# A change to a kernel

A Trainium2 kernel in raw Bass. Each change is traced through the code before it is run; then its result is given, and at the end why.

## The inputs

From the reference program:

~~~python
kernel_name = 'mk_early_fusion_d1_tok_img768_r4_aaea8b'
~~~

The reference program's inputs, by name, type and shape:

~~~text
x: float32 [8, 3, 96, 96]
txt: float32 [8, 128, 192]
L0_tok_proj_w: float32 [192, 768]
L0_tok_proj_b: float32 [192]
L0_tok_pos_embed: float32 [1, 36, 192]
L0_attn_e: float32 [2, 512, 192]
L0_attn_p: float32 [2, 512, 192]
L0_attn_ln_w: float32 [192]
L0_attn_W_qk: float32 [12, 192]
L0_attn_W_o: float32 [192, 2304]
L0_attn_wte: float32 [50257, 192]
L0_ffn_ln_w: float32 [192]
L0_ffn_w_router: float32 [192, 16]
L0_ffn_wi: float32 [16, 192, 768]
L0_ffn_wo: float32 [16, 768, 192]
~~~

## The kernel

This version passes the check below. Parts that the changes do not touch are left out, as marked.

~~~python
import numpy as np
import concourse.bass as bass
from concourse import mybir
from contextlib import ExitStack
NBATCH, SEQ, EMB, HEADS = 8, 164, 192, 12
IMG = 36
EF = 2 * IMG
SA = 128
SB = SEQ - SA
EC = 96
E0, E1 = 128, EMB - 128
HB = 3
# ... lines 13 to 16 left out
SLOTS = NBATCH + NBT
# ... lines 18 to 21 left out
NSLOT = 4
VOCAB = 50257
WR = 14
# ... lines 25 to 47 left out
GROUPS = [(0, 8), (8, 9), (9, 10), (10, 11)]
STAGE = [(0, 9), (9, SLOTS)]
def program(nc, patches, projw, projb, pos, txtA, txtB, txtBp, wqk, lnw, lnc, wte, wo_attn,
# ... lines 51 to 57 left out
    with ctx:
# ... lines 59 to 62 left out
        def sem(name):
            return ctx.enter_context(nc.semaphore(name))
# ... lines 65 to 70 left out
        H = sb("H", [128, SLOTS, EMB])
        hB = sb("hB", [SB, NBATCH, EMB])
# ... lines 73 to 76 left out
        wr_sb = sb("wr_sb", [EC, 2, EXP])
        rstd = sb("rstd", [128, 2, NBATCH])
        nmr = sb("nmr", [128, 2, NBATCH])
# ... lines 80 to 82 left out
        zT = sb("zT", [EC, 2, SEQ])
        w2 = sb("w2", [EC, 2, HEADS])
        Awf = sb("AwA", [128, 2 * HEADS * SA])
        AwA, AwB = Awf[0:EC, :].rearrange("p (k h s) -> p k h s", k=2, h=HEADS), sb("AwB", [EC, 2, HEADS, SB])
        PA, PB = sb("PA", [128, HEADS, SA]), sb("PB", [HB * SB, NG, SEQ])
        PTA = [sb(f"PTA{x}", [128, HEADS, SA], f32r) for x in "HL"]
        PTB0, PTB1 = ([sb(f"PTB{i}{x}", [128, HEADS, SB], f32r) for x in "HL"] for i in range(2))
        negmax, lsum, rn = sb("negmax", [128, 16]), sb("lsum", [128, 16]), sb("rn", [128, 16])
        rinv = sb("rinv", [128, 16])
        oTA, oTB = sb("oTA", [128, WCH, SA]), sb("oTB", [128, WCH, NBATCH * SB])
        wbuf = sb("wbuf", [128, WBUF * WR * EMB])
        wchunk = [wbuf[:, i * WR * EMB:(i + 1) * WR * EMB] for i in range(WBUF)]
        WIN, WON = 2 * FC * 128, FC * EMB
        wx = [sb(f"wx{q}", [128, WIN + WON]) for q in range(NSLOT)]
        wi_sb = [w[0:EC, 0:WIN].rearrange("p (k c m) -> p k c m", k=2, c=FC) for w in wx]
        wo_x = [w[:, WIN:WIN + WON].rearrange("p (c e) -> p c e", c=FC) for w in wx]
        wtail = sb("wtail", [WTAIL, EMB])
        plain = wx[0][:, :]
        psums = wx[1][:, 0:WPLAIN * EMB]
# ... lines 102 to 111 stand in the diff
        nT = wbuf[0:EC, 0:2 * SLOTS * 128].rearrange("p (k n) -> p k n", k=2)
        pay = sb("pay", [128, SLOTS, DW])
        payf = pay[:, :, :].rearrange("p j w -> p (j w)")
        mat32 = payf[:, 0:NMAT * 128]
        norm, base = pay[:, :, D_X:D_X + EMB], pay[:, :, D_BASE:D_BASE + EMB]
        drow = H[:, :, :]
        xb = [Awf[0:T, q * DW:(q + 1) * DW] for q in range(XBUF)]
        ysb = [paf[0:T, p * EMB:(p + 1) * EMB] for p in range(2)]
        yrow = [sb(f"yrow{p}", [T, 1], i32) for p in range(2)]
        xT = paf[0:EC, 2 * EMB:2 * EMB + 2 * T].rearrange("p (k n) -> p k n", k=2)
        hT = Awf[:, XBUF * DW:XBUF * DW + FC * T].rearrange("p (c n) -> p c n", c=FC)
        fst = sb("fst", [128, SLOTS, 6])
        fmv = sb("fmv", [128, SLOTS, 2])
        var = sb("var", [128, 2, SLOTS])
        rsq, nwt = sb("rsq", [128, 2, SLOTS]), sb("nwt", [128, 2, SLOTS])
# ... lines 127 to 142 left out
        ln96, one = sb("ln96", [EC, 2]), sb("one", [128, 1])
# ... lines 144 to 146 left out
        bS = [pb("bS0"), pb("bS1")]
        bT = [pb("bT0"), pb("bT1")]
        bO = [pb("bO0"), pb("bO1")]
        bE = pb("bE")
        bJ = pb("bJ")
        cst_in, cst2_in, mat_in, pat_in, txt_in, hb_in, pos_in, w_in, late_in, wo_in = (sem(n) for n in
            ("cst_in", "cst2_in", "mat_in", "pat_in", "txt_in", "hb_in", "pos_in", "w_in", "late_in", "wo_in"))
        wte_in = [sem(f"wte_in{i}") for i in range(WBUF)]
        wte_first = sem("wte_first")
        plain_in, plain_used = sem("plain_in"), sem("plain_used")
        wtail_in, wte_added, dve_step, pool_step = (sem(n) for n in ("wtail_in", "wte_added", "dve_step", "pool_step"))
        emb_ready, embT_ready, tok_ready, tok_added = (sem(n) for n in ("emb_ready", "embT_ready", "tok_ready", "tok_added"))
        z_ready, v_ready, aw_ready, aw0_ready, awB0_ready = (sem(n) for n in ("z_ready", "v_ready", "aw_ready", "aw0_ready", "awB0_ready"))
        ws_ready = sem("ws_ready")
        bf_ready, mat_ready = sem("bf_ready"), sem("mat_ready")
        score_ready, max_ready, exp_ready, rn_ready, p_ready = (sem(n) for n in
            ("score_ready", "max_ready", "exp_ready", "rn_ready", "p_ready"))
        t_ready, t_used = sem("t_ready"), sem("t_used")
        o_ready, o_used, e_ready, e_used = (sem(n) for n in ("o_ready", "o_used", "e_ready", "e_used"))
        j_ready, j_used, jb_ready = sem("j_ready"), sem("j_used"), sem("jb_ready")
        acc_ready, avg_sum, avg_ready, c_ready, c_used = (sem(n) for n in ("acc_ready", "avg_sum", "avg_ready", "c_ready", "c_used"))
        tl_used, vl_ready, vz_ready = (sem(n) for n in ("tl_used", "vl_ready", "vz_ready"))
        rinv_ready, w2_ready = sem("rinv_ready"), sem("w2_ready")
        var_ready, pow_ready, basepar_ready, base_ready = (sem(n) for n in ("var_ready", "pow_ready", "basepar_ready", "base_ready"))
        norm_ready, nT_sum, nT_ready, lg_ready, le_ready, lx_ready = (sem(n) for n in
            ("norm_ready", "nT_sum", "nT_ready", "lg_ready", "le_ready", "lx_ready"))
        oh_ready, rank_ready, kp_ready, grank_ready, pos_ready, tab_ready = (sem(n) for n in
            ("oh_ready", "rank_ready", "kp_ready", "grank_ready", "pos_ready", "tab_ready"))
        jb_used, hc_ready = sem("jb_used"), sem("hc_ready")
        be_ready, be_row = sem("be_ready"), sem("be_row")
        ohz_ready, zero_ready, zero_done, scattered = sem("ohz_ready"), sem("zero_ready"), sem("zero_done"), sem("scattered")
        wi_in, wox_in = ([sem(f"{n}{p}") for p in range(NSLOT)] for n in ("wi_in", "wox_in"))
        x_in = [sem(f"x_in{q}") for q in range(XBUF)]
        xT_sum, xT_ready = sem("xT_sum"), sem("xT_ready")
        h0_sum, h1_sum, h0_ready, h1_ready, y_sum, y_ready = (sem(n) for n in
            ("h0_sum", "h1_sum", "h0_ready", "h1_ready", "y_sum", "y_ready"))
        y_out = [sem(f"y_out{p}") for p in range(2)]
        drop_ready, drop_out, pool_seq, ones_ready = (sem(n) for n in ("drop_ready", "drop_out", "pool_seq", "ones_ready"))
        even_stored, odd_stored = sem("even_stored"), sem("odd_stored")
        def is0(b):
            return isinstance(b, int) and b == 0
# ... lines 188 to 204 left out
        def pt_round(q, x, bank):
            if q < 3:
                return PTA[x][:, 4 * q:4 * q + 4, :], bank[:, 0:4 * SA].rearrange("p (h s) -> p h s", h=4)
            if q == 3:
                return PTB0[x][:, :, :], bank[:, 0:HEADS * SB].rearrange("p (h s) -> p h s", h=HEADS)
            return PTB1[x][0:SB, :, :], bank[0:SB, 0:HEADS * SB].rearrange("p (h s) -> p h s", h=HEADS)
        def o_round(b, g):
            if g < 3:
                return oTA[:, 4 * g:4 * g + 4, :], bO[g % 2][:, 0:4 * SA].rearrange("p (h s) -> p h s", h=4)
            return oTB[:, 0:HEADS, ds(b * SB, SB)], bO[1][:, 0:HEADS * SB].rearrange("p (h s) -> p h s", h=HEADS)
        def e_round(b, g):
            if g < 3:
                return oTA[:, HEADS + 2 * g:HEADS + 2 * g + 2, :], bE[:, 0:2 * SA].rearrange("p (h s) -> p h s", h=2)
            return oTB[:, HEADS:WCH, ds(b * SB, SB)], bE[:, 0:6 * SB].rearrange("p (h s) -> p h s", h=6)
# ... lines 219 to 223 left out
        BANK = (1, 0, 0, 1, 0)
# ... lines 225 to 229 left out
        def _(sp):
            def plain_loads(sp):
                for n in range(WPLAIN):
                    if n:
                        sp.wait_ge(plain_used, 4 * n)
# ... lines 235 to 245 stand in the diff
            sp.dma_start(H[0:BP, NBATCH:SLOTS, :], txtBp).then_inc(late_in, 16)
            sp.dma_start(cst2[:], cst2_d[:, 0:C_MAT]).then_inc(cst2_in, 16)
            sp.dma_start(wtail[:], wte[VOCAB - WTAIL:VOCAB, :]).then_inc(wtail_in, 16)
            sp.dma_start(mat32, cst2_d[:, C_MAT:NCST2]).then_inc(mat_in, 16)
            plain_loads(sp)
            for w in wte_in:
                sp.wait_ge(w, 16 * ((WCHUNKS - WPLAIN) // WBUF - 1))
            sp.wait_ge(zero_ready, 1)
            for n in range(XROWS // (ZB * T)):
                sp.dma_start(xd[n * ZB * T:(n + 1) * ZB * T, :].rearrange("(p n) e -> p n e", n=ZB),
                             zeros[0:T, :].unsqueeze(1).to_broadcast([T, ZB, DW])).then_inc(zero_done, 16)
            def weights(e, q):
                sp.dma_start(wi_sb[q], wi[ds(e, 1)].rearrange("x p k c m -> (x p) k c m")).then_inc(wi_in[q], 16)
                sp.dma_start(wo_x[q], wo[ds(e, 1)].rearrange("x p c e -> (x p) c e")).then_inc(wox_in[q], 16)
            for q in range(2, NSLOT):
                weights(q, q)
            sp.wait_ge(acc_ready, 1)
            for q in range(2):
                weights(q, q)
            sp.wait_ge(scattered, 16 * SLOTS)
            for q in range(XBUF - 1):
                rows(sp, q, q)
            nb = count_blocks(sp)
            def block_loads(i, q, extra):
                b = i * XBUF + q
                if extra:
                    with sp.If(b + NSLOT < nb):
                        e = sp.value_load(beI[0:1, ds(b + NSLOT - EXP, 1)], min_val=0, max_val=EXP - 1)
                        sp.wait_ge(y_sum, b + 1)
                        weights(e, q)
                else:
                    sp.wait_ge(y_sum, b + 1)
# ... lines 278 to 285 left out
            with sp.If(EXP < nb):
                block_loads(EXP // XBUF - 1, XBUF - 1, True)
                with sp.Fori(EXP // XBUF, (MAXB + XBUF - 1) // XBUF) as i:
                    for q in range(XBUF):
                        with sp.If(i * XBUF + q + 1 < nb):
                            block_loads(i, q, True)
            sp.wait_ge(y_out[0], (nb + 1) // 2 * 16)
            sp.sem_inc(even_stored, 1)
            sp.wait_ge(y_out[1], nb // 2 * 16)
            sp.sem_inc(odd_stored, 1)
            sp.wait_ge(drop_out, 16 * SLOTS)
        @block.gpsimd
        def _(pool):
# ... lines 299 to 310 left out
            pool.wait_ge(pool_step, 2)
            nc.gpsimd.memset(zeros[:, D_ROW:D_ROW + 1], float(BIG)).then_inc(zero_ready, 1)
            def rsqrt(y, x, k):
# ... lines 314 to 320 stand in the diff
                    hs, ss, dst = (slice(4 * g, 4 * g + 4), slice(0, SA), AwA) if g < 3 else (slice(0, HEADS), slice(SA, SEQ), AwB)
                    for k in ks:
                        o = dst[:, k, hs, :]
                        nc.gpsimd.tensor_tensor(o, zT[:, k, ss].unsqueeze(1).to_broadcast(list(o.shape)),
                                                w2[:, k, hs].unsqueeze(2).to_broadcast(list(o.shape)),
                                                ALU.mult).then_inc(aw_ready, 1)
            def add_wte(c, s, before):
                if is0(before):
# ... lines 329 to 332 left out
                pool.dma_start(wchunk[s], wv[:, ds(c, 1), :].rearrange("p c x -> p (c x)"), accum_op=ALU.add,
                               max_dma_last_dim=WR * EMB * 4 // 2).then_inc(wte_in[s], 16)
            def add_wte_nth(i, r):
                add_wte(6 * i + r + WBUF, r % 2, 3 * i + r // 2)
            def normalise(b, rounds=range(SPR)):
                for r in rounds:
                    pool.wait_ge(rn_ready, SPR * b + r + 1)
                    if r < 3:
                        t, q = PA[:, 4 * r:4 * r + 4, :], rn[:, 4 * r:4 * r + 4]
                    else:
                        q0 = 2 * (r - 3)
# ... lines 344 to 357 stand in the diff
                    if r is not None and k < 3:
                        add_wte_nth(i, r + k)
                    if k == 0:
                        weigh(b + 1, t_before(b, "z") + 1, (0, 1), (0, 1))
                    elif k == 1:
                        weigh(b + 1, t_before(b, "z") + 1, (0, 1), (2,))
# ... lines 364 to 366 left out
                    elif k == 2:
                        normalise(b + 1, (1,))
                        weigh(b + 1, t_before(b, "z") + 1, (0, 1), (3,))
# ... lines 370 to 373 left out
            def add_mean():
                pool.wait_ge(c_used, 1)
                pool.wait_ge(j_used, NBATCH - 2)
                nc.gpsimd.tensor_tensor(H[:, 0:NBATCH, :], H[:, 0:NBATCH, :], cN[:, :].unsqueeze(1).to_broadcast([128, NBATCH, EMB]),
# ... lines 378 to 384 stand in the diff
            iteration(NBATCH - 2, 0, None)
            normalise(LAST, range(3, SPR))
            for g in range(1, len(GROUPS)):
# ... lines 388 to 397 left out
            for B, (k0, k1) in enumerate(STAGE):
                pool.wait_ge(pos_ready, B + 1)
                pool.wait_ge(base_ready, k1)
                for j in range(k0, k1):
# ... lines 402 to 409 left out
                pool.sem_inc(pool_seq, 1)
                to_out(ysb[q % 2], yrow[q % 2][:, 0:1], y_out[q % 2])
            for_blocks(pool, nb, block_step)
# ... lines 413 to 419 stand in the diff
                act.dma_start(dst, src).then_inc(w_in, 16)
            for dst, src in ((lncol[:], lnc), (flnb[:], flnw), (wr_sb[:], wrt)):
                act.dma_start(dst, src).then_inc(late_in, 16)
            act.wait_ge(cst_in, 16)
# ... lines 424 to 435 stand in the diff
                                     ACT.Copy).then_inc(t_used, 1)
            def values(b):
                act.wait_ge(z_ready, 2 * (b + 1))
                if not is0(b):
                    act.wait_ge(e_ready, 4 * b)
                for v, z, n in ((vA, zA, 128), (vB, zB, SB)):
                    nc.scalar.activation(v[0][0:n, 0:E0], z[0:n, 0:E0], ACT.Copy)
                    nc.scalar.activation(v[0][0:n, E0 + E1:E0 + 2 * E1], z[0:n, E0:EMB], ACT.Copy).then_inc(v_ready, 1)
            def exps(b, rounds):
                for r in rounds:
                    act.wait_ge(max_ready, SPR * b + r + 1)
                    bank = bS[r % 2]
                    if r < 3:
                        for j in range(4):
                            h = 4 * r + j
                            last = nc.scalar.activation(PA[:, h, :], bank[:, j * SA:(j + 1) * SA], ACT.Exp,
                                                        bias=negmax[:, h:h + 1], accum_out=lsum[:, h:h + 1])
                    else:
                        for j in range(2):
                            q = 2 * (r - 3) + j
                            last = nc.scalar.activation(PB[:, q, :], bank[0:HB * SB, j * SEQ:(j + 1) * SEQ], ACT.Exp,
                                                        bias=negmax[0:HB * SB, 12 + q:13 + q],
                                                        accum_out=lsum[0:HB * SB, 12 + q:13 + q])
                    last.then_inc(exp_ready, 1)
            def t_copy(b, q):
                act.wait_ge(t_ready, t_before(b, q) + 1)
                dst, src = pt_round(q, 0, bT[BANK[q]])
                nc.scalar.activation(dst, src, ACT.Copy).then_inc(t_used, 1)
            def o_copy(b, g):
                act.wait_ge(o_ready, 4 * b + g + 1)
                dst, src = o_round(b, g)
                nc.scalar.activation(dst, src, ACT.Copy, scale=lncol[:, 0:1]).then_inc(o_used, 1)
# ... lines 468 to 488 left out
            act.wait_ge(w2_ready, 1)
            act.wait_ge(t_used, 1)
            for h in range(HEADS):
# ... lines 492 to 497 stand in the diff
            act.wait_ge(late_in, 16 * 4)
            iteration(0)
            iteration(1)
            act.wait_ge(mat_in, 16)
            nc.scalar.activation(mat[:, :, :].rearrange("p m s -> p (m s)"), mat32, ACT.Copy).then_inc(mat_ready, 1)
            with act.Fori(2, LAST) as b:
                iteration(b)
            def bases(g):
                act.wait_ge(basepar_ready, g + 1)
                for k in range(*GROUPS[g]):
                    nc.scalar.activation(base[:, k, :], H[:, ORD[k], :], ACT.Identity, bias=nmb[:, k:k + 1],
                                         scale=rsq1[:, k:k + 1]).then_inc(base_ready, 1)
            def nt_copy(done, k, j0, bank):
                act.wait_ge(nT_sum, done)
                nc.scalar.activation(nT[:, k, j0 * 128:(j0 + 4) * 128], bank[0:EC, 0:512], ACT.Copy).then_inc(nT_ready, 1)
            def nt_slot(done, j, bank):
                act.wait_ge(nT_sum, done)
                nc.scalar.activation(nT[:, :, j * 128:(j + 1) * 128], bank[0:EC, 0:256].rearrange("p (k n) -> p k n", k=2),
                                     ACT.Copy).then_inc(nT_ready, 1)
            def lx_exp(B):
                k0, k1 = STAGE[B]
                act.wait_ge(le_ready, B + 1)
                nc.scalar.activation(lx[:, k0:k1, :], lg[:, k0:k1, :], ACT.Exp).then_inc(lx_ready, 1)
# ... lines 521 to 544 left out
            def hidden(b):
                act.wait_ge(h0_sum, b + 1)
                nc.scalar.activation(hT[:, 0:4, :], bO[0][:, 0:4 * T].rearrange("p (c n) -> p c n", c=4), ACT.Relu).then_inc(h0_ready, 1)
# ... lines 548 to 572 left out
        def _(dve):
            chain = [0]
            def link(ins):
                chain[0] += 1
                ins.then_inc(dve_step, 1)
                dve.wait_ge(dve_step, chain[0])
            def newton(x, y, t):
                link(nc.vector.tensor_tensor(t, y, y, ALU.mult))
                link(nc.vector.tensor_tensor(t, t, x, ALU.mult))
                link(nc.vector.tensor_scalar(t, t, -0.5, 1.5, ALU.mult, ALU.add))
                link(nc.vector.tensor_tensor(y, y, t, ALU.mult))
            nc.vector.memset(ones[:], 1.0).then_inc(ones_ready, 1)
            nc.vector.memset(one[:], 1.0)
            nc.vector.memset(oneX[:], 1.0)
            nc.vector.memset(H[BP:128, NBATCH:SLOTS, :], 0.0).then_inc(ohz_ready, 1)
            link(nc.vector.memset(mv[:, :, :, :].rearrange("p a b c -> p (a b c)"), 1.0))
# ... lines 589 to 611 stand in the diff
                link(last)
                for b in range(b0, b1):
                    last = nc.vector.bn_aggr(mv[:, 0, b, :], st6[:, 0, b, :])
                link(last)
                nc.vector.tensor_scalar(nmr[:, :, b0:b1], mv[:, :, b0:b1, 1], 1.0 + eps, eps * eps, ALU.mult, ALU.add).then_inc(var_ready, 1)
            def factors(b0, b1, k):
                x, y, t = nmr[:, :, b0:b1], rstd[:, :, b0:b1], nwz[:, :, b0:b1]
                dve.wait_ge(pow_ready, k)
# ... lines 620 to 629 stand in the diff
                nc.vector.tensor_scalar(zB[0:SB, :], hB[:, ds(b, 1), :].rearrange("p b e -> p (b e)"), rstd[0:SB, 1, ds(b, 1)],
                                        nmr[0:SB, 1, ds(b, 1)], ALU.mult, ALU.add).then_inc(z_ready, 1)
            def row_max(b, r):
                dve.wait_ge(score_ready, SPR * b + r + 1)
                if r < 3:
                    nc.vector.tensor_reduce(negmax[:, 4 * r:4 * r + 4], bS[r % 2][:, :].rearrange("p (h s) -> p h s", h=4),
                                            X, ALU.max, negate=True).then_inc(max_ready, 1)
                else:
                    q = 12 + 2 * (r - 3)
                    nc.vector.tensor_reduce(negmax[0:HB * SB, q:q + 2], bS[r % 2][0:HB * SB, 0:2 * SEQ].rearrange("p (h s) -> p h s", h=2),
                                            X, ALU.max, negate=True).then_inc(max_ready, 1)
            def row_factor(b, r):
                dve.wait_ge(exp_ready, SPR * b + r + 1)
                n, q0, q1, c = (128, 4 * r, 4 * r + 4, C_NA) if r < 3 else (HB * SB, 6 + 2 * r, 8 + 2 * r, C_NB)
# ... lines 644 to 646 left out
            def t_low(b, q):
                dve.wait_ge(t_used, t_before(b, q) + 1)
                dst, src = pt_round(q, 1, bT[BANK[q]])
                nc.vector.tensor_tensor(dst, src, pt_round(q, 0, bT[0])[0], ALU.subtract).then_inc(tl_used, 1)
# ... lines 651 to 654 left out
            def value_low(b):
                dve.wait_ge(v_ready, 2 * (b + 1))
                for v, z, n in ((vA, zA, 128), (vB, zB, SB)):
# ... lines 658 to 661 left out
            def plain_sum(b, k):
                dve.wait_ge(plain_in, 16 * (b + 1))
                q = slice(k * EMB // 4, (k + 1) * EMB // 4)
                nc.vector.tensor_reduce(psums.rearrange("p (n e) -> p n e", e=EMB)[:, ds(b, 1), q].rearrange("p n e -> p (n e)"),
                                        plain.rearrange("p (r e) -> p e r", e=EMB)[:, q, :], X, ALU.add).then_inc(plain_used, 1)
            def wo_sum(i):
                c = ds(i * WSC, WSC)
                nc.vector.tensor_reduce(ws[:, 0, c], wo_sb[:, 0:HEADS, c].rearrange("p h e -> p e h"), X, ALU.add)
                nc.vector.tensor_reduce(ws[:, 1, c], wo_sb[:, HEADS:WCH, c].rearrange("p h e -> p e h"), X, ALU.add).then_inc(ws_ready, 1)
            def plain_total():
                dve.wait_ge(plain_used, 4 * WPLAIN)
                dve.wait_ge(wtail_in, 16)
                link(nc.vector.tensor_reduce(wsum[:, :], psums.rearrange("p (n e) -> p e n", e=EMB), X, ALU.add))
                link(nc.vector.tensor_tensor(wsum[0:WTAIL, :], wsum[0:WTAIL, :], wtail[:, :], ALU.add))
            def slot_total(s):
                dve.wait_ge(wte_in[s], 16 * ((WCHUNKS - WPLAIN) // WBUF - 1))
                for k in range(2):
                    q = slice(k * EMB // 2, (k + 1) * EMB // 2)
                    last = nc.vector.tensor_reduce(wfold[:, q], wchunk[s].rearrange("p (r e) -> p e r", e=EMB)[:, q, :], X, ALU.add)
                link(last)
                last = nc.vector.tensor_tensor(wsum[:, :], wsum[:, :], wfold[:, :], ALU.add)
# ... lines 683 to 686 left out
            def residual_b(i):
                dve.wait_ge(jb_ready, i + 1)
                j = NBATCH + i
                nc.vector.tensor_tensor(H[0:BP, j, :], JBANK[i][0:BP, 0:EMB], H[0:BP, j, :], ALU.add).then_inc(jb_used, 1)
                dve.wait_ge(jb_used, i + 1)
            def residual(b):
                dve.wait_ge(j_ready, b + 1)
                row = H[:, ds(b, 1), :].rearrange("p b e -> p (b e)")
# ... lines 695 to 703 stand in the diff
                                    w2[:, 0, :].unsqueeze(2).to_broadcast([EC, HEADS, SB]), ALU.mult).then_inc(awB0_ready, 1)
# ... lines 705 to 716 stand in the diff
                row_max(b, 4)
                row_factor(b, 3)
                row_factor(b, 4)
            def iteration(b):
                t_low(b, 0)
                t_low(b, 1)
                b_rows(b)
                e_copy(b, 0)
                t_low(b, 2)
                e_copy(b, 1)
# ... lines 727 to 732 stand in the diff
                t_low(b, 4)
                row_max(b + 1, 1)
                plain_sum(b, 2)
# ... lines 736 to 743 left out
                if not is0(b):
# ... lines 745 to 750 left out
            def mean():
                dve.wait_ge(avg_sum, 1)
                nc.vector.tensor_scalar(avg[:, :], bJ[:, 0:2], 1.0 / VOCAB, None, ALU.mult).then_inc(avg_ready, 1)
            def mean_rows():
                dve.wait_ge(c_ready, 1)
                link(nc.vector.tensor_copy(cS[:, :], bJ[:, 0:EMB]))
                nc.vector.tensor_scalar(cN[:, :], bJ[:, 0:EMB], cst[:, C_NA:C_NA + 1], -1.0, ALU.mult, ALU.mult).then_inc(c_used, 1)
                for i in range(NBT):
                    last = nc.vector.scalar_tensor_tensor(H[:, NBATCH + i, :], cS[:, :], cst[:, C_NBP + i:C_NBP + i + 1],
                                                          H[:, NBATCH + i, :], ALU.mult, ALU.add)
                link(last)
            def row_stats(k0, k1):
                for k in range(k0, k1):
                    last = nc.vector.bn_stats(fst[:, k, :], H[:, ORD[k], :])
                link(last)
            def variance(g):
                k0, k1 = GROUPS[g]
                for k in range(k0, k1):
                    last = nc.vector.bn_aggr(fmv[:, k, :], fst[:, k, :])
                link(last)
                v = fmv[:, k0:k1, 1]
                link(nc.vector.tensor_scalar(var[:, 0, k0:k1], v, 1e-5, None, ALU.add))
# ... lines 773 to 779 stand in the diff
                    last = nc.vector.tensor_scalar(norm[:, k, :], H[:, ORD[k], :], fmv[:, k, 0:1], rsq[:, 1, k:k + 1],
                                                   ALU.subtract, ALU.mult)
                link(last)
            def weighted(g):
                k0, k1 = GROUPS[g]
                nc.vector.tensor_tensor(norm[:, k0:k1, :], norm[:, k0:k1, :],
                                        flnb[:, :].unsqueeze(1).to_broadcast([128, k1 - k0, EMB]), ALU.mult).then_inc(norm_ready, 1)
                link(nc.vector.tensor_scalar(rsq1[:, k0:k1], rsq[:, 0, k0:k1], 1.0, None, ALU.add))
                nc.vector.scalar_tensor_tensor(nmb[:, k0:k1], fmv[:, k0:k1, 0], -1.0, rsq[:, 0, k0:k1], ALU.mult,
# ... lines 789 to 795 left out
            def routed(B):
                (k0, k1), s = STAGE[B], STAGE[B][1] - STAGE[B][0]
                bc = [128, s, EXP]
                dve.wait_ge(lg_ready, B + 1)
                logits = bS[1][:, k0 * EXP:k1 * EXP].rearrange("p (j x) -> p j x", j=s)
                em = cst2[:, C_EM:C_EM + EXP].unsqueeze(1).to_broadcast(bc)
                l, t = part(lg, B), part(l1, B)
                link(nc.vector.tensor_reduce(part(lmax, B), logits, X, ALU.max))
                nc.vector.tensor_tensor(l, logits, part(lmax, B).unsqueeze(2).to_broadcast(bc), ALU.subtract).then_inc(le_ready, 1)
# ... lines 805 to 809 left out
                nc.vector.tensor_tensor(part(oh, B), em, part(lidx, B).unsqueeze(2).to_broadcast(bc), ALU.is_equal).then_inc(oh_ready, 1)
# ... lines 811 to 822 left out
            def place(B):
# ... lines 824 to 837 left out
                if B:
                    link(nc.vector.tensor_tensor(bex[:, :], cum[:, :, :].rearrange("p t x -> p (t x)"),
                                                 cst2[:, C_BI:C_BI + 1].to_broadcast([128, 2 * EXP]), ALU.is_le))
                    nc.vector.tensor_reduce(beC[:, :], bex[:, :], X, ALU.add).then_inc(be_ready, 1)
# ... lines 842 to 856 left out
                nc.vector.tensor_tensor(part(posI, B), part(drop, B), part(posF, B), ALU.add).then_inc(pos_ready, 1)
# ... lines 858 to 936 left out
            nc.vector.tensor_scalar(nbI[:, 0:1], cum[0:1, 1, EXP - 1:EXP], 1.0 / T, EXP + 0.25, ALU.mult, ALU.add).then_inc(tab_ready, 1)
            dve.wait_ge(base_ready, SLOTS)
            for j in range(SLOTS):
                n = 128 if ORD[j] < NBATCH else BP
                nc.vector.scalar_tensor_tensor(drow[0:n, ORD[j], :], norm[0:n, j, :], pay[0:n, j, D_RP:D_RP + 1], base[0:n, j, :], ALU.mult, ALU.add)
            link(nc.vector.scalar_tensor_tensor(dropF[:, :], kept[:, :], float(BIG), pay[:, :, D_ROW], ALU.mult, ALU.add))
            nc.vector.tensor_copy(dropI[:, :], dropF[:, :]).then_inc(drop_ready, 1)
            def xt_copy(b):
                dve.wait_ge(xT_sum, b + 1)
                nc.vector.tensor_copy(xT, bT[1][0:EC, 0:2 * T].rearrange("p (k n) -> p k n", k=2)).then_inc(xT_ready, 1)
            nb = count_blocks(dve)
            xt_copy(0)
            def block_step(i, q):
                b, p = i * XBUF + q, q % 2
                dve.wait_ge(h1_sum, b + 1)
                nc.vector.tensor_scalar(hT[:, 4:6, :], bO[1][:, 0:2 * T].rearrange("p (c n) -> p c n", c=2), 0.0, None,
                                        ALU.max).then_inc(h1_ready, 1)
                xt_copy(b + 1)
                if q >= 2 or not is0(i):
# ... lines 956 to 958 left out
                nc.vector.scalar_tensor_tensor(ysb[p], bE[0:T, 0:EMB], xb[q][:, D_RP:D_RP + 1], xb[q][:, D_BASE:D_BASE + EMB],
                                               ALU.mult, ALU.add).then_inc(y_ready, 1)
            for_blocks(dve, nb, block_step)
        @block.tensor
        def _(pe):
            SPLIT = ((0, 0), (1, 0), (0, 1))
            def mm(o, l, r, start=True, stop=True):
                return nc.tensor.matmul(o, l, r, start=start, stop=stop, skip_group_check=True)
            def stay_warm(bank, n):
# ... lines 968 to 995 stand in the diff
            def z_transpose(b, par):
                pe.wait_ge(z_ready, 2 * (b + 1))
                pe.wait_ge(cst_in, 16)
                for k in range(2):
                    nc.tensor.transpose(bT[par][0:EC, k * SEQ:k * SEQ + SA], zA[:, k * EC:(k + 1) * EC], ident)
                    last = nc.tensor.transpose(bT[par][0:EC, k * SEQ + SA:k * SEQ + SA + 128], zB[:, k * EC:(k + 1) * EC], ident)
                last.then_inc(t_ready, 1)
            def score(b, r, first=False):
                bank = bS[r % 2]
                if is0(b):
                    pe.wait_ge(aw0_ready, min(r + 1, 3))
                    pe.wait_ge(aw_ready, min(r + 1, 4))
                    if r >= 3:
                        pe.wait_ge(awB0_ready, 1)
                else:
                    pe.wait_ge(aw_ready, 8 * b - 4 + min(2 * r + 2, 8))
                if not first:
                    pe.wait_ge(exp_ready, SPR * b + max(r - 1, 0))
                if r < 3:
                    mm(bank[:, :].rearrange("p (h s) -> p h s", h=4), idb[:, :], mask4, True, False)
                    for j in range(4):
                        for k in range(2):
                            last = mm(bank[:, j * SA:(j + 1) * SA], AwA[:, k, 4 * r + j, :], zT[:, k, 0:SA], False, k == 1)
                else:
                    mm(bank[0:HS, 0:2 * SEQ].rearrange("p (h s) -> p h s", h=2), idb[0:HS, 0:HS], mask2, True, False)
                    for j in range(2):
                        q = 2 * (r - 3) + j
                        for k in range(2):
                            last = mm(bank[0:HS, j * SEQ:(j + 1) * SEQ], AwB[:, k, HB * q:HB * (q + 1), :].rearrange("p h s -> p (h s)"), zT[:, k, :], False, k == 1)
                last.then_inc(score_ready, 1)
            def p_transpose(b, q):
# ... lines 1027 to 1034 left out
                bank = bT[BANK[q]]
                if q < 3:
                    for j in range(4):
                        last = nc.tensor.transpose(bank[:, j * SA:(j + 1) * SA], PA[:, 4 * q + j, :], ident)
                else:
                    for g in range(NG):
                        if q == 3:
                            last = nc.tensor.transpose(bank[:, g * HS:(g + 1) * HS], PB[:, g, 0:SA], ident[0:HS, 0:HS])
                        else:
                            last = nc.tensor.transpose(bank[0:SB, g * HS:(g + 1) * HS], PB[:, g, SA:SEQ], ident[0:HS, 0:HS])
                last.then_inc(t_ready, 1)
            def value(b, g):
# ... lines 1047 to 1053 stand in the diff
                elif g > 1:
                    pe.wait_ge(o_used, 4 * b + g - 1)
                pe.wait_ge(tl_used, 5 * b + (g + 1 if g < 3 else 5))
                o = bO[g % 2]
                for i, (x, y) in enumerate(SPLIT):
                    if g < 3:
                        last = mm(o[:, :].rearrange("p (h s) -> p h s", h=4), vA[x][:, 0:E0], PTA[y][:, 4 * g:4 * g + 4, :], i == 0, i == 2)
                    else:
                        oo = o[:, 0:HEADS * SB].rearrange("p (h s) -> p h s", h=HEADS)
                        mm(oo, vA[x][:, 0:E0], PTB0[y][:, :, :], i == 0, False)
                        last = mm(oo, vB[x][:, 0:E0], PTB1[y][:, :, :], False, i == 2)
                last.then_inc(o_ready, 1)
                if g or not is0(b):
                    pe.wait_ge(e_used, 4 * b + g)
                for odd in range(2):
                    part = slice(E0 + (1 - odd) * E1, E0 + (3 - odd) * E1)
                    for i, (x, y) in enumerate(SPLIT):
                        first, final = odd == 0 and i == 0, odd == 1 and i == 2
                        if g < 3:
                            last = mm(bE[:, 0:2 * SA].rearrange("p (h s) -> p h s", h=2), vA[x][:, part],
                                      PTA[y][:, 4 * g + odd:4 * g + 4:2, :], first, final)
                        else:
                            ee = bE[:, 0:6 * SB].rearrange("p (h s) -> p h s", h=6)
                            mm(ee, vA[x][:, part], PTB0[y][:, odd:HEADS:2, :], first, False)
                            last = mm(ee, vB[x][:, part], PTB1[y][:, odd:HEADS:2, :], False, final)
                last.then_inc(e_ready, 1)
            def project(b, c0, c1):
                if c0 == 0:
                    pe.wait_ge(wo_in, 16)
                    if not is0(b):
# ... lines 1084 to 1086 left out
                for c in range(c0, c1):
                    last = mm(bJ[:, 0:EMB], oTA[:, c, :], wo_sb[:, c, :], c == 0, c == WCH - 1)
                if c1 == WCH:
                    last.then_inc(j_ready, 1)
            def b_scores(b):
# ... lines 1092 to 1097 stand in the diff
                    p_transpose(b, 1)
                    score(b, 4)
# ... lines 1100 to 1111 stand in the diff
                mm(bJ[:, 0:1], wsum[:, 0:E0], one[:, :])
                mm(bJ[0:E1, 1:2], wsum[:, E0:EMB], one[:, :])
                mm(bJ[E1:128, 1:2], wsum[:, E0:EMB], one[:, :]).then_inc(avg_sum, 1)
            def mean_projected():
                pe.wait_ge(avg_ready, 1)
                pe.wait_ge(ws_ready, NBATCH - 2)
                for k in range(2):
                    last = mm(bJ[:, 0:EMB], avg[:, k:k + 1].to_broadcast([128, 128]), ws[:, k, :], k == 0, k == 1)
                last.then_inc(c_ready, 1)
            def project_b(i, c0=0, c1=WCH):
# ... lines 1122 to 1127 left out
                for c in range(c0, c1):
                    last = mm(JBANK[i][0:BP, 0:EMB], oTB[:, c, i * BP:(i + 1) * BP], wo_sb[:, c, :], c == 0, c == WCH - 1)
                if c1 == WCH:
                    last.then_inc(jb_ready, 1)
            def iteration(b, final=False):
                start(b)
                if final:
                    project_b(0)
# ... lines 1136 to 1142 stand in the diff
                    pe.wait_ge(jb_used, 2)
                value(b, 0)
                p_transpose(b, 2)
                if final:
# ... lines 1147 to 1150 left out
                score(b + 1, 0)
# ... lines 1152 to 1156 left out
                score(b + 1, 1)
                value(b, 3)
                project(b, 4, 10)
                score(b + 1, 2)
# ... lines 1161 to 1165 left out
            def logits(j0, j1, done):
                pe.wait_ge(nT_ready, done)
                for j in range(j0, j1):
                    for k in range(2):
                        last = mm(bS[1][:, j * EXP:(j + 1) * EXP], nT[:, k, j * 128:(j + 1) * 128], wr_sb[:, k, :], k == 0, k == 1)
# ... lines 1171 to 1252 left out
            mm(bS[0][0:1, 0:MAXB], beC[:, 0:1], ident[:, 0:MAXB]).then_inc(be_row, 1)
# ... lines 1254 to 1261 left out
            def block_step(i, q):
# ... lines 1263 to 1265 left out
                for c in range(FC):
                    bank, cc = (bO[0], c) if c < 4 else (bO[1], c - 4)
# ... lines 1268 to 1348 left out
~~~

## The check

Each version is built for the chip and then run in the instruction-level simulator with its race detector on. The run must end, and the outputs must be finite and agree with the reference within bounds. A version can fail by a data race, a semaphore race, a deadlock, NaN or inf, wrong values, a read of memory that it has not written, or a refusal by the build. The simulator fills memory that was never written with NaN and refuses most reads of bytes that still belong to an earlier tile.

## Change 1, to the kernel above

~~~diff
--- before.py
+++ after.py
@@ -102,10 +102,10 @@
         WSC = EMB // (NBATCH - 2)
         wfold = wx[1][:, WPLAIN * EMB:(WPLAIN + 1) * EMB]
         cS, cN = sb("cS", [128, EMB]), sb("cN", [128, EMB])
-        pat_sb = Awf[:, 0:6 * 288].rearrange("p (k n) -> p k n", k=6)
-        pw_sb = Awf[:, 1728:1728 + 6 * EMB].rearrange("p (k e) -> p k e", k=6)
+        pat_sb = wx[2][:, 0:6 * 288].rearrange("p (k n) -> p k n", k=6)
+        pw_sb = wx[3][:, 0:6 * EMB].rearrange("p (k e) -> p k e", k=6)
         paf = PA[:, :, :].rearrange("p h s -> p (h s)")
-        embT = paf[0:EC, 0:576].rearrange("p (k n) -> p k n", k=2)
+        embT = wx[3][0:EC, 6 * EMB:6 * EMB + 576].rearrange("p (k n) -> p k n", k=2)
         posb, pbb = cS[0:IMG, :], cN[0:IMG, :]
         st6 = sb("st6", [128, 2, NBATCH, 6])
         mv = sb("mv", [128, 2, NBATCH, 2])
@@ -235,11 +235,13 @@
                     sp.dma_start(plain, wv[:, WCHUNKS - WPLAIN + n, :]).then_inc(plain_in, 16)
             sp.dma_start(pw_sb, projw).then_inc(pat_in, 16)
             sp.dma_start(pat_sb, patches).then_inc(pat_in, 16)
-            sp.dma_start(H[IMG:128, 0:NBATCH, :], txtA).then_inc(txt_in, 16)
+            sp.dma_start(hB[:], txtB).then_inc(hb_in, 16)
+            for b in range(0, NBATCH, 2):
+                sp.dma_start(H[IMG:128, b:b + 2, :], txtA[:, b:b + 2, :]).then_inc(txt_in, 16)
             sp.wait_ge(cst_in, 16)
             sp.wait_ge(hb_in, 16)
             sp.wait_ge(pos_in, 32)
-            sp.wait_ge(txt_in, 16)
+            sp.wait_ge(txt_in, 16 * 4)
             sp.dma_start(wo_sb[:, :, :], wo_attn).then_inc(wo_in, 16)
             for s in range(WBUF):
                 sp.dma_start(wchunk[s], wv[:, s, :]).then_inc(wte_first, 16)
@@ -314,7 +316,8 @@
                 pool.wait_ge(var_ready, k)
                 nc.gpsimd.tensor_tensor(y, x, mhalf[0:y.shape[0], 0:x.shape[1] * x.shape[2]].rearrange("p (a b) -> p a b", a=2),
                                         ALU.pow).then_inc(pow_ready, 1)
-            rsqrt(rstd[:, :, 0:2], nmr[:, :, 0:2], 1)
+            for b in range(2):
+                rsqrt(rstd[:, :, b:b + 1], nmr[:, :, b:b + 1], b + 1)
             def weigh(b, n, ks, gs=range(4)):
                 pool.wait_ge(t_used, n)
                 for g in gs:
@@ -344,14 +347,13 @@
                         t, q = PB[:, q0:q0 + 2, :], rn[0:HB * SB, 12 + q0:14 + q0]
                     nc.gpsimd.tensor_tensor(t, t, q.unsqueeze(2).to_broadcast(list(t.shape)), ALU.mult).then_inc(p_ready, 1)
             pool.wait_ge(w2_ready, 1)
-            weigh(0, 1, (1,), range(3))
-            rsqrt(rstd[:, :, 2:NBATCH], nmr[:, :, 2:NBATCH], 2)
-            weigh(0, 1, (1,), (3,))
+            weigh(0, 1, (1,))
             normalise(0, range(1))
             add_wte(2, 0, 0)
             normalise(0, range(1, 2))
             add_wte(3, 1, 0)
             normalise(0, range(2, 3))
+            rsqrt(rstd[:, :, 2:NBATCH], nmr[:, :, 2:NBATCH], 3)
             def iteration(b, i, r):
                 normalise(b, range(3, SPR))
                 for k in range(4):
@@ -378,7 +380,7 @@
                                         ALU.add).then_inc(hc_ready, 1)
             def ffn_rsqrt(g):
                 k0, k1 = GROUPS[g]
-                rsqrt(rsq[:, :, k0:k1], var[:, :, k0:k1], 3 + g)
+                rsqrt(rsq[:, :, k0:k1], var[:, :, k0:k1], 4 + g)
             with pool.Fori(0, (NBATCH - 2) // 2) as i:
                 iteration(2 * i, i, 2)
                 iteration(2 * i + 1, i, 5)
@@ -413,7 +415,6 @@
         @block.scalar
         def _(act):
             act.dma_start(cst[:], cst_d).then_inc(cst_in, 16)
-            act.dma_start(hB[:], txtB).then_inc(hb_in, 16)
             for dst, src in ((posb, pos), (pbb, projb)):
                 act.dma_start(dst, src).then_inc(pos_in, 16)
             for dst, src in ((w2[:], wqk), (ln96[:], lnw)):
@@ -424,12 +425,10 @@
             nc.scalar.activation(idb[:], ident, ACT.Copy).then_inc(bf_ready, 1)
             nc.scalar.activation(maskA[:], cst[:, C_MA:C_MA + SA], ACT.Copy).then_inc(bf_ready, 1)
             nc.scalar.activation(maskB[:], cst[:, C_MB:C_MB + SEQ], ACT.Copy).then_inc(bf_ready, 1)
-            act.wait_ge(emb_ready, 1)
-            nc.scalar.activation(embT[:, :, 0:EF], bT[1][0:EC, 0:256].rearrange("p (k n) -> p k n", k=2)[:, :, 0:EF],
-                                 ACT.Copy).then_inc(embT_ready, 1)
-            for k in range(2):
-                act.wait_ge(emb_ready, k + 2)
+            def emb_copy(k):
+                act.wait_ge(emb_ready, k + 1)
                 nc.scalar.activation(embT[:, k, EF:NBATCH * IMG], bO[k][0:EC, EF:NBATCH * IMG], ACT.Copy).then_inc(embT_ready, 1)
+            emb_copy(0)
             def zt_copy(n, par):
                 act.wait_ge(t_ready, n)
                 nc.scalar.activation(zT[:, :, :], bT[par][0:EC, 0:2 * SEQ].rearrange("p (k s) -> p k s", k=2),
@@ -492,6 +491,7 @@
                 last = nc.scalar.activation(AwA[:, 0, h, :], zT[:, 0, 0:SA], ACT.Copy, scale=w2[:, 0, h:h + 1])
                 if h % 4 == 3:
                     last.then_inc(aw0_ready, 1)
+            emb_copy(1)
             act.wait_ge(vz_ready, 9)
             values(0)
             exps(0, range(3))
@@ -589,23 +589,27 @@
             eps = 1e-5
             def add_patches(j):
                 dve.wait_ge(tok_ready, j + 1)
-                bank = (bT[0], bE, bJ, bO[1])[j]
-                nc.vector.tensor_tensor(H[0:IMG, 2 * j:2 * j + 2, :],
-                                        bank[0:IMG, 0:2 * EMB].rearrange("p (b e) -> p b e", b=2),
-                                        posb.unsqueeze(1).to_broadcast([IMG, 2, EMB]), ALU.add).then_inc(tok_added, 1)
+                b, m = (j, 1) if j < 2 else (2 * (j - 1), 2)
+                bank, c = (bT[1], j * EMB) if j < 2 else ((bE, bJ, bO[1])[j - 2], 0)
+                nc.vector.tensor_tensor(H[0:IMG, b:b + m, :],
+                                        bank[0:IMG, c:c + m * EMB].rearrange("p (b e) -> p b e", b=m),
+                                        posb.unsqueeze(1).to_broadcast([IMG, m, EMB]), ALU.add).then_inc(tok_added, 1)
                 dve.wait_ge(tok_added, j + 1)
-            dve.wait_ge(hb_in, 16)
-            for b in range(NBATCH):
-                last = nc.vector.bn_stats(st6[0:SB, 1, b, :], hB[:, b, :])
-            link(last)
-            for b in range(NBATCH):
-                nc.vector.bn_aggr(mv[0:SB, 1, b, :], st6[0:SB, 1, b, :])
+            def text_stats(b0, b1):
+                for b in range(b0, b1):
+                    last = nc.vector.bn_stats(st6[0:SB, 1, b, :], hB[:, b, :])
+                link(last)
+                for b in range(b0, b1):
+                    last = nc.vector.bn_aggr(mv[0:SB, 1, b, :], st6[0:SB, 1, b, :])
+                link(last)
             dve.wait_ge(pos_in, 16 * 2)
             link(nc.vector.tensor_tensor(posb, posb, pbb, ALU.add))
             dve.wait_ge(w_in, 16 * 2)
             link(nc.vector.tensor_tensor(w2[:, :, :], w2[:, :, :], ln96[:, :].unsqueeze(2).to_broadcast([EC, 2, HEADS]), ALU.mult))
             link(nc.vector.tensor_tensor(w2[:, :, :], w2[:, :, :], w2[:, :, :], ALU.mult))
             nc.vector.tensor_scalar(w2[:, :, :], w2[:, :, :], float(EMB) ** -0.5, None, ALU.mult).then_inc(w2_ready, 1)
+            dve.wait_ge(hb_in, 16)
+            text_stats(0, 2)
             def variances(b0, b1):
                 for b in range(b0, b1):
                     last = nc.vector.bn_stats(st6[:, 0, b, :], H[:, b, :])
@@ -620,10 +624,12 @@
                 newton(x, y, t)
                 link(nc.vector.tensor_scalar(x, mv[:, :, b0:b1, 0], -1.0, None, ALU.mult))
                 link(nc.vector.tensor_tensor(x, x, y, ALU.mult))
+            dve.wait_ge(txt_in, 16)
             add_patches(0)
-            dve.wait_ge(txt_in, 16)
-            variances(0, 2)
-            factors(0, 2, 1)
+            variances(0, 1)
+            add_patches(1)
+            variances(1, 2)
+            factors(0, 1, 1)
             def z(b):
                 nc.vector.tensor_scalar(zA[:, :], H[:, ds(b, 1), :].rearrange("p b e -> p (b e)"), rstd[:, 0, ds(b, 1)],
                                         nmr[:, 0, ds(b, 1)], ALU.mult, ALU.add).then_inc(z_ready, 1)
@@ -695,9 +701,8 @@
                 nc.vector.tensor_tensor(row, bJ[:, 0:EMB], row, ALU.add).then_inc(j_used, 1)
             dve.wait_ge(vz_ready, 3)
             z(0)
-            for j in range(1, 4):
-                add_patches(j)
-            variances(2, NBATCH)
+            text_stats(2, NBATCH)
+            factors(1, 2, 2)
             row_max(0, 0)
             dve.wait_ge(t_used, 1)
             nc.vector.tensor_tensor(AwB[:, 0, :, :], zT[:, 0, SA:SEQ].unsqueeze(1).to_broadcast([EC, HEADS, SB]),
@@ -705,12 +710,16 @@
             row_max(0, 1)
             row_factor(0, 0)
             value_low(0)
+            add_patches(2)
             row_factor(0, 1)
             row_max(0, 2)
             dve.wait_ge(t_ready, 1)
             z(1)
+            add_patches(3)
+            add_patches(4)
             row_factor(0, 2)
-            factors(2, NBATCH, 2)
+            dve.wait_ge(txt_in, 16 * 4)
+            variances(2, NBATCH)
             dve.wait_ge(late_in, 16 * 4)
             def b_rows(b):
                 row_max(b, 3)
@@ -727,6 +736,8 @@
                 e_copy(b, 2)
                 plain_sum(b, 0)
                 row_max(b + 1, 0)
+                if is0(b):
+                    factors(2, NBATCH, 3)
                 plain_sum(b, 1)
                 t_low(b, 3)
                 row_factor(b + 1, 0)
@@ -773,7 +784,7 @@
                 nc.vector.tensor_scalar(var[:, 1, k0:k1], v, 1.0 + 1e-6, 1e-11, ALU.mult, ALU.add).then_inc(var_ready, 1)
             def row_scales(g):
                 k0, k1 = GROUPS[g]
-                dve.wait_ge(pow_ready, 3 + g)
+                dve.wait_ge(pow_ready, 4 + g)
                 newton(var[:, :, k0:k1], rsq[:, :, k0:k1], nwt[:, :, k0:k1])
             def centre(k0, k1):
                 for k in range(k0, k1):
@@ -968,28 +979,25 @@
                 for _ in range(n):
                     mm(bank[:, :], ones[:, :], ones[:, :].unsqueeze(1).to_broadcast([128, 4, 128]))
             pe.wait_ge(ones_ready, 1)
-            stay_warm(bS[0], 14)
+            stay_warm(bS[0], 17)
             pe.wait_ge(pat_in, 32)
             def embed(o, k2, n0, n1):
                 for k in range(6):
                     last = mm(o, pw_sb[:, k, k2 * EC:(k2 + 1) * EC], pat_sb[:, k, n0:n1], k == 0, k == 5)
                 return last
+            def embed_rows(b):
+                for k in range(6):
+                    last = mm(bT[1][0:IMG, b * EMB:(b + 1) * EMB], pat_sb[:, k, b * IMG:(b + 1) * IMG], pw_sb[:, k, :], k == 0, k == 5)
+                last.then_inc(tok_ready, 1)
             def token_transpose(j):
-                bank = (bT[0], bE, bJ, bO[1])[j]
+                bank = (bE, bJ, bO[1])[j - 1]
                 for c in range(4):
                     b, k = 2 * j + c // 2, c % 2
                     last = nc.tensor.transpose(bank[0:IMG, c * EC:(c + 1) * EC], embT[:, k, b * IMG:(b + 1) * IMG], ident[0:EC, 0:EC])
                 last.then_inc(tok_ready, 1)
-            embed(bT[1][0:EC, 0:EF], 0, 0, EF)
-            embed(bT[1][0:EC, 128:128 + EF], 1, 0, EF).then_inc(emb_ready, 1)
+            embed_rows(0)
+            embed_rows(1)
             embed(bO[0][0:EC, EF:NBATCH * IMG], 0, EF, NBATCH * IMG).then_inc(emb_ready, 1)
-            pe.wait_ge(cst_in, 16)
-            pe.wait_ge(embT_ready, 1)
-            token_transpose(0)
-            embed(bO[1][0:EC, EF:NBATCH * IMG], 1, EF, NBATCH * IMG).then_inc(emb_ready, 1)
-            pe.wait_ge(embT_ready, 3)
-            for j in range(1, 4):
-                token_transpose(j)
             HS = HB * SB
             mask4 = maskA[:, :].unsqueeze(1).to_broadcast([128, 4, SA])
             mask2 = maskB[0:HS, :].unsqueeze(1).to_broadcast([HS, 2, SEQ])
@@ -1047,7 +1055,7 @@
                 if g == 0:
                     pe.wait_ge(vl_ready, 2 * (b + 1))
                     if is0(b):
-                        pe.wait_ge(tok_added, 4)
+                        pe.wait_ge(tok_added, 5)
                         pe.wait_ge(vz_ready, 9)
                     else:
                         pe.wait_ge(o_used, 4 * b)
@@ -1092,6 +1100,8 @@
                 score(b, 3)
                 score(b, 4)
             def start(b):
+                if is0(b):
+                    pe.wait_ge(tok_added, 2)
                 p_transpose(b, 0)
                 if is0(b):
                     score(b, 3)
@@ -1100,12 +1110,16 @@
                 else:
                     p_transpose(b, 1)
                     b_scores(b)
-            stay_warm(bS[0], 6)
+            stay_warm(bS[0], 3)
             z_transpose(0, 0)
-            stay_warm(bS[0], 6)
+            embed(bO[1][0:EC, EF:NBATCH * IMG], 1, EF, NBATCH * IMG).then_inc(emb_ready, 1)
             pe.wait_ge(bf_ready, 3)
-            for r in range(3):
-                score(0, r, r < 2)
+            score(0, 0, True)
+            pe.wait_ge(embT_ready, 2)
+            for j in range(1, 4):
+                token_transpose(j)
+            score(0, 1, True)
+            score(0, 2)
             def wte_mean():
                 pe.wait_ge(acc_ready, 1)
                 pe.wait_ge(j_used, NBATCH - 2)
@@ -1136,7 +1150,7 @@
                     project_b(1)
                 pe.wait_ge(tl_used, 5 * b + 1)
                 if is0(b):
-                    pe.wait_ge(tok_added, 4)
+                    pe.wait_ge(tok_added, 5)
                 z_transpose(b + 1, 1)
                 if final:
                     wte_mean()
~~~

### Trace

1. The hunks in order.
- Views: `pat_sb` moves from `Awf` to `wx[2]`, `pw_sb` to `wx[3]`, and `embT` from `PA` to `wx[3]` columns 1152 to 1728.
- SP: the `hB` load moves here. The `H` text load becomes four DMAs on `txt_in`, and SP waits for 64.
- Pool: `rsqrt` splits into k = 1, 2, 3, with the third after `normalise(0, range(2, 3))`. The FFN rounds use 4+g.
- ACT: `emb_copy(0)`, then `emb_copy(1)` after `aw0`. The copy from `bT[1]` is gone.
- DVE: `add_patches` has five rounds, the first two from `bT[1]`. `text_stats`, `variances` and `factors` are split.
- PE: `embed_rows(0)` and `embed_rows(1)` go into `bT[1]`. The k=1 embed and three token transposes come later. `start` gains a wait, and the `tok_added` thresholds become 5.

2. Do the new views fit? `hT[:, 4:6]` and `c - 4` indicate FC = 6, so WIN = 2\*6\*128 = 1536, WON = 6\*192 = 1152, and one `wx` holds 2688 columns. `pat_sb` uses 1728. `pw_sb` uses 0:1152 and `embT` 1152:1728, which are disjoint. `plain` and `psums` are on `wx[0]` and `wx[1]`. The views fit.

3. Can `weights(2, 2)` or `weights(3, 3)` overwrite `pat_sb`, `pw_sb` or `embT` too early? SP first waits for the final counts of `wte_in`. The later adds come after `normalise`, whose `rn_ready` follows scores. On PE, `score(0, 1)` stands after the last `token_transpose`, so PE's reads are past by then. ACT's writes to `embT` come before `embT_ready` reaches 2, which PE awaits. The overwrite is ordered.

4. Is `embT` written before it is read? Transposes j = 1..3 read columns 72 to 288 of each k, and `emb_copy` writes EF = 72 to 288. `pe.wait_ge(embT_ready, 2)` covers both copies. The removed `embT_ready` value belonged to columns 0:72, which nothing reads now.

5. `txt_in`: the loop `for b in range(0, NBATCH, 2)` issues four DMAs, to H slots 0:2, 2:4, 4:6 and 6:8, each `.then_inc(txt_in, 16)`. No wait stands between them, so all four can be in flight, with a total of 64. DVE then runs `dve.wait_ge(txt_in, 16)`, `add_patches(0)`, `variances(0, 1)`, and `bn_stats` reads `H[:, 0, :]`, including partitions 36 to 127 written by the first DMA.

6. Does 16 mean that the first DMA landed? By the Trainium skill's DMA page, each completion is up to sixteen separate +1 increments from engines that finish independently. Two DMAs in flight on one semaphore can therefore fill a count early. The destination has 92 partitions. If k follows the slowest dimension and both sides have 92, the largest divisor up to 16 is 4: each DMA adds 12 at once on HWDGE, and four DMAs can raise `txt_in` to 48 before any data lands. Even if k were different, the same queue does not make all 16 of the first DMA's increments land before any of the others'. Value 16 can be met by increments of different DMAs.

7. Does another line close it? The DVE waits before it are, apart from its own `dve_step` links, `pos_in`, `w_in` and `hb_in`. `hb_in` covers only `hB`, issued before the text. `tok_ready` comes from PE, which waits for `pat_in`. None follows the first text DMA. The full `16 * 4` wait on DVE comes only before `variances(2, NBATCH)`, after H slots 0 and 1 have been read. The old code had one DMA and one value, 16. Of the printed multi-DMA semaphores, `pos_in`, `pat_in`, `w_in` and `late_in` are awaited at their totals, and `plain_in` is paced by `plain_used`. This wait is a new intermediate one over unpaced increments.

8. PSUM `bT[1]`: `embed_rows(0)` writes [0:36, 0:192] and signals `tok_ready`. `embed_rows(1)` follows without a wait and writes [0:36, 192:384] in the same bank and quadrants. DVE's `add_patches(0)` needs only `tok_ready` 1 and reads columns 0:192. Are they ordered? No printed line makes DVE wait for the second group or PE for the first read. The bytes are disjoint, but the Trainium skill's PSUM page makes two engines on one bank × quadrant at one moment a collision, even on different columns. This is a second fault. On a chip it needs overlap in time, and the text load may delay DVE until PE is past row 1.

9. Do the accumulation bits survive? Group 0 has finished before group 1 starts, so clearing the zero region loses no sum.

10. `bT[1]` reuse: `p_transpose(0, 0)` uses `BANK[0]` = 1. `start` waits for `tok_added` 2, so both reads are past. `z_transpose(1, 1)` waits for `tok_added` 5.

11. `bO[1]`: the k=1 embed is read by `emb_copy(1)`, and transpose j=3 overwrites it after `embT_ready` 2. `add_patches(4)` reads it, and `value(0, 0)` waits for `tok_added` 5. Banks `bE` and `bJ` are covered by the same threshold.

12. Indices: for j = 0, 1, b = j and m = 1. For j = 2, 3, 4, b = 2, 4, 6 and m = 2, from `bE`, `bJ`, `bO[1]`. All eight rows are served and `tok_ready` reaches 5.

13. Variance counts: DVE raises `var_ready` to 1, 2 and 3, and Pool raises `pow_ready` to 1, 2 and 3. `factors` wait for exactly these, and FFN group 0 uses 4. `text_stats(0, 2)` and `text_stats(2, NBATCH)` precede the uses of their rows.

14. Is there a cycle? PE needs `z_ready` 2 for `z_transpose(0, 0)`. DVE needs only the embed rows and `pow_ready` 1. ACT's `emb_copy(1)` follows `zT`, and PE has issued the k=1 embed by then. PE's `score(0, 0)` needs `aw0_ready` and `aw_ready`, both after `zT`. DVE's `row_max(0, 1)` needs the transposes, which need only ACT. Pool's third `rsqrt` needs `rn_ready` 3 and then `var_ready` 3; DVE produces both in that order without needing Pool's third power. `factors(2, NBATCH, 3)` sits after `row_max(1, 0)`, whose scores need Pool's iteration 0, past that `rsqrt`. No cycle shows.

15. Aw counts: `weigh(0, 1, (1,))` still gives four increments, matching `8 * b - 4`. The new DVE operands use one PSUM input and start at partition 0, so they are legal.

16. Weighing: the `txt_in` wait at 16 is ambiguous on every schedule, and DVE meets it before its first `bT[1]` read. The bank overlap comes second. The forecast is a semaphore race on `txt_in`, with the unordered read of `H[:, 0, :]` as its consequence. What could overturn it is a checker that takes one queue's DMAs as completing in order and judges PSUM by bytes.

Verdict before the run: it fails with a semaphore race (chance of passing: 25 in 100).

### Result

The version failed with a semaphore race.

~~~text
SemaphoreRace: DVE (I-1380) waits for semaphore $104 txt_in >= 16, which can be met by SP (I-55) (incremented it to 16) and also by SP (I-58) (incremented it to 64): on hardware the wait may pass after either.
~~~

## Trying a fix

Steps 5 to 7 found this: I-55 is the first text DMA, which brings `txt_in` to 16, and I-58 the fourth, at 64. DVE I-1380 waits for 16. The first load needs its own semaphore. Step 8's `bT[1]` overlap is mended too, by waiting for both row groups.

~~~diff
--- before.py
+++ after.py
@@ -154,4 +154,5 @@
         wte_in = [sem(f"wte_in{i}") for i in range(WBUF)]
         wte_first = sem("wte_first")
+        txt0_in = sem("txt0_in")
         plain_in, plain_used = sem("plain_in"), sem("plain_used")
         wtail_in, wte_added, dve_step, pool_step = (sem(n) for n in ("wtail_in", "wte_added", "dve_step", "pool_step"))
@@ -238,9 +239,10 @@
             sp.dma_start(hB[:], txtB).then_inc(hb_in, 16)
             for b in range(0, NBATCH, 2):
-                sp.dma_start(H[IMG:128, b:b + 2, :], txtA[:, b:b + 2, :]).then_inc(txt_in, 16)
+                sp.dma_start(H[IMG:128, b:b + 2, :], txtA[:, b:b + 2, :]).then_inc(txt_in if b else txt0_in, 16)
             sp.wait_ge(cst_in, 16)
             sp.wait_ge(hb_in, 16)
             sp.wait_ge(pos_in, 32)
-            sp.wait_ge(txt_in, 16 * 4)
+            sp.wait_ge(txt0_in, 16)
+            sp.wait_ge(txt_in, 16 * 3)
             sp.dma_start(wo_sb[:, :, :], wo_attn).then_inc(wo_in, 16)
             for s in range(WBUF):
@@ -589,5 +591,5 @@
             eps = 1e-5
             def add_patches(j):
-                dve.wait_ge(tok_ready, j + 1)
+                dve.wait_ge(tok_ready, max(j + 1, 2))
                 b, m = (j, 1) if j < 2 else (2 * (j - 1), 2)
                 bank, c = (bT[1], j * EMB) if j < 2 else ((bE, bJ, bO[1])[j - 2], 0)
@@ -625,5 +627,5 @@
                 link(nc.vector.tensor_scalar(x, mv[:, :, b0:b1, 0], -1.0, None, ALU.mult))
                 link(nc.vector.tensor_tensor(x, x, y, ALU.mult))
-            dve.wait_ge(txt_in, 16)
+            dve.wait_ge(txt0_in, 16)
             add_patches(0)
             variances(0, 1)
@@ -719,5 +721,5 @@
             add_patches(4)
             row_factor(0, 2)
-            dve.wait_ge(txt_in, 16 * 4)
+            dve.wait_ge(txt_in, 16 * 3)
             variances(2, NBATCH)
             dve.wait_ge(late_in, 16 * 4)
~~~

Only the first load raises `txt0_in`, so 16 proves slots 0 and 1. The other three total 48, which SP and DVE await in full. PE issues `embed_rows(1)` right after `embed_rows(0)` without waiting for DVE in between, so `tok_ready` 2 adds no cycle. One more semaphore is needed. The remaining risk is a left-out wait on `txt_in`, or a fault in the moved views or split statistics that the first message hid; both seem unlikely. Chance of passing: 85 in 100.

The patched version passed the check.

The run confirms that a semaphore for the first text load alone, with totals of 16 and 48 and together with the `tok_ready` hunk, satisfies the check; the patched version was not run on a chip. The patch cures the `txt_in` fault. The `tok_ready` hunk also keeps DVE's first `bT[1]` read behind PE's second row group and gives up that overlap. No run tested it alone, so it is not shown that the check asked for it.

## Why change 1 failed

The rule is in the Trainium skill's DMA page: a DMA runs on up to 16 engines that finish independently, so a count below the total of several unpaced DMAs in flight names none of them. Before the change one DMA wrote these rows, and its full 16 was the whole count.

A chip would be harmed too: `bn_stats` and `z(0)` could read stale partitions 36 to 127 of H. How often was not measured.

The trace in hindsight. The forecast was right. Steps 5 to 7 decided it, and they hold. The divisor 4 of 92 and 4 × 12 = 48 recount correctly; 12 at once assumes that the source side also has 92. Step 14 is false at "DVE needs only the embed rows and `pow_ready` 1": before `z(0)` DVE also waits for `pos_in`, `w_in`, `hb_in`, `txt_in` and `vz_ready` 3, and no increment of `vz_ready` is printed, so its no-cycle finding leaned partly on unseen lines. Step 8's overlap in `bT[1]` is ordered away in the patched version by the wait for `tok_ready` 2. The message names only `txt_in`, and no run shows whether the checker would have reported the bank.

To carry over. When one DMA is split into several on the same semaphore, check every wait below the new total. A partial count proves the early loads only if the increments that it does not count are ordered after the wait, or after the increments that it counts. Otherwise give the early part its own semaphore, pace the later loads, or wait for the total.
